# A change to a kernel

A Trainium2 kernel in Tile for eight cores. Each change is traced through the code before it is run; then its result is given, and at the end why.

## The inputs

From the reference program:

~~~python
kernel_name = 'mk_flamingo_gated_d1_seqx_r8_43eec0'
~~~

The reference program's inputs, by name, type and shape, before any split over the cores:

~~~text
x: bfloat16 [4, 256, 256]
ctx_1024: bfloat16 [4, 256, 128]
g_xattn: bfloat16 [1]
g_ffn: bfloat16 [1]
L0_xattn_in_proj_w: bfloat16 [256, 128]
L0_xattn_conv_w: bfloat16 [256, 1, 4]
L0_xattn_conv_b: bfloat16 [256]
L0_xattn_x_proj_w: bfloat16 [40, 256]
L0_xattn_dt_proj_w: bfloat16 [256, 8]
L0_xattn_dt_proj_b: bfloat16 [256]
L0_xattn_A_log: bfloat16 [256, 16]
L0_xattn_D: bfloat16 [256]
L0_ffn_gate_w: bfloat16 [32, 256]
L0_ffn_w_gate_proj: bfloat16 [32, 96, 256]
L0_ffn_w_up_proj: bfloat16 [32, 96, 256]
L0_ffn_w_down_proj: bfloat16 [32, 256, 96]
~~~

## The kernel

This version passes the check below.

~~~python
import dataclasses
import numpy as np
import ml_dtypes
import concourse.bass as bass
from concourse import mybir
from concourse.replica_groups import get_cc_xor_peer_info
AF = mybir.ActivationFunctionType
OP = mybir.AluOpType
BF = mybir.dt.bfloat16
F32 = mybir.dt.float32
FR = mybir.dt.float32r
GROUPS = [list(range(8))]
NEG = -3.0e38
def input_shard_spec():
    b = ("core_a", "core_b")
    e = ("core_a", "core_b", "hbm")
    return {
        "x": (b, "hbm", None),
        "ctx_1024": (b, None, None),
        "L0_xattn_dt_proj_w": ("hbm", None),
        "L0_xattn_dt_proj_b": ("hbm",),
        "L0_xattn_A_log": ("hbm", None),
        "L0_xattn_D": ("hbm",),
        "L0_ffn_w_gate_proj": (e, None, None),
        "L0_ffn_w_up_proj": (e, None, None),
        "L0_ffn_w_down_proj": (e, None, None),
    }
def _tup(p):
    return dataclasses.astuple(p) if dataclasses.is_dataclass(p) else tuple(p)
def _sel():
    c = np.zeros((64, 12, 128), np.float32)
    for j in range(24):
        m = j // 4
        for q in range(128):
            c[32 * (m % 2) + (j * 128 + q) // 96, (m // 2) * 4 + j % 4, q] = 1.0
    return c.astype(ml_dtypes.bfloat16)
def kernel(tc, ins, outs):
    nc = tc.nc
    out = outs[0]
    V, S, G, T = nc.vector, nc.scalar, nc.gpsimd, nc.tensor
    ET = mybir.EngineType
    seldram = nc.inline_tensor(_sel(), name="kselect")
    pid = nc.vector.partition_id()
    hid = pid % 2
    with tc.manual_schedule(engines={ET.PE, ET.Activation, ET.DVE, ET.Pool, ET.SP}):
        _body(tc, nc, ins, out, V, S, G, T, seldram, hid)
def _body(tc, nc, ins, out, V, S, G, T, seldram, hid):
    ET = mybir.EngineType
    with tc.sbuf_pool(name="sb", bufs=1) as sb:
        def t(shape, dt, name):
            return sb.tile(shape, dt, name=name)
        idt = t([128, 128], BF, "idt")
        gbt = t([128, 8], BF, "gbt")
        ctx = t([128, 2, 128], BF, "ctx")
        inw = t([128, 2, 128], BF, "inw")
        cw = t([128, 2, 4], BF, "cw")
        cb = t([128, 2], BF, "cb")
        xpw = t([40, 256], BF, "xpw")
        dtw = t([128, 8], BF, "dtw")
        dtb = t([128, 1], BF, "dtb")
        alog = t([128, 16], BF, "alog")
        dd = t([128, 1], BF, "dd")
        gx = t([128, 1], BF, "gx")
        gf = t([128, 1], BF, "gf")
        xt = t([128, 256], BF, "xt")
        gw = t([32, 256], BF, "gw")
        wgn = t([128, 3, 256], BF, "wgn")
        wun = t([128, 3, 256], BF, "wun")
        wdn = t([128, 2, 4, 96], BF, "wdn")
        sel = t([64, 12, 128], BF, "sel")
        V.memset(idt[:], 1.0)
        V.memset(gbt[:], 1.0)
        warm = t([128, 512], BF, "warm")
        V.memset(warm[:], 0.0)
        G.affine_select(out=idt[:], in_=idt[:], pattern=[[-1, 128]], compare_op=OP.is_equal, fill=0.0, base=0, channel_multiplier=1)
        D = nc.sync.dma_start
        D(out=alog[:], in_=ins["L0_xattn_A_log"][:, :])
        D(out=cw[:], in_=ins["L0_xattn_conv_w"][:].rearrange("(a p) o k -> p a (o k)", p=128))
        D(out=inw[:], in_=ins["L0_xattn_in_proj_w"][:].rearrange("(a p) d -> p a d", p=128))
        D(out=ctx[:], in_=ins["ctx_1024"][0].rearrange("(a p) d -> p a d", p=128))
        D(out=xpw[:], in_=ins["L0_xattn_x_proj_w"][:, :])
        D(out=dtw[:], in_=ins["L0_xattn_dt_proj_w"][:, :])
        D(out=cb[:], in_=ins["L0_xattn_conv_b"][:].rearrange("(a p) -> p a", p=128))
        D(out=dtb[:], in_=ins["L0_xattn_dt_proj_b"][:].unsqueeze(1))
        D(out=wgn[:], in_=ins["L0_ffn_w_gate_proj"][:].rearrange("e i h -> (e i) h").rearrange("(c p) h -> p c h", p=128))
        D(out=wun[:], in_=ins["L0_ffn_w_up_proj"][:].rearrange("e i h -> (e i) h").rearrange("(c p) h -> p c h", p=128))
        D(out=dd[:], in_=ins["L0_xattn_D"][:].unsqueeze(1))
        D(out=xt[:], in_=ins["x"][0])
        for hh in range(2):
            D(out=wdn[:, hh], in_=ins["L0_ffn_w_down_proj"][:].rearrange("e (a p) i -> a p e i", p=128)[hh])
        D(out=gx[:], in_=ins["g_xattn"][:].unsqueeze(0).to_broadcast([128, 1]))
        D(out=gf[:], in_=ins["g_ffn"][:].unsqueeze(0).to_broadcast([128, 1]))
        D(out=gw[:], in_=ins["L0_ffn_gate_w"][:, :])
        D(out=sel[:], in_=seldram[:, :, :])
        ident = idt[:]
        gb = gbt[:]
        mhalf = t([128, 1], F32, "mhalf")
        V.memset(mhalf[:], -0.5)
        ctxT = t([128, 260], FR, "ctxT")
        V.memset(ctxT[:, 0:4].bitcast(F32), 0.0)
        dA = [t([128, 2, 256], F32, f"dA{g}") for g in range(8)]
        for g in range(8):
            V.memset(dA[g][:, :, 0:1], 0.0)
        wgu = t([128, 2, 2, 384], BF, "wgu")
        wdt = t([128, 3, 256], BF, "wdt")
        wguA = t([128, 8, 2, 2, 384], BF, "wguA")
        wdA = t([128, 8, 3, 256], BF, "wdA")
        rx = t([128, 2, 128], BF, "rx")
        oall = t([128, 8, 256], BF, "oall")
        szT = t([128, 2, 128], BF, "szT")
        xs = t([128, 2, 256], FR, "xs")
        Brep = t([128, 256], BF, "Brep")
        Crep = t([128, 256], BF, "Crep")
        dsp = t([128, 256], FR, "dsp")
        du = t([128, 256], BF, "du")
        selA = t([128, 128, 16], FR, "selA")
        selI = t([128, 128, 16], BF, "selI")
        diagD = t([128, 128], FR, "diagD")
        xown = t([128, 256], FR, "xown")
        gwT = t([128, 2, 32], BF, "gwT")
        tgx = t([128, 1], F32, "tgx")
        tgf = t([128, 1], F32, "tgf")
        ysend = t([128, 2, 128], BF, "ysend")
        dbu = [None] * 8
        with tc.psum_pool(name="pf", bufs=1, reuse_waits="tile") as pf, tc.collective(
                replica_groups=GROUPS, shared_outs=[wguA[:], rx[:], wdA[:], oall[:]], sems=4) as cc:
            r_gu, r_y, r_wd, r_o = cc.sems
            bk = lambda i, shape, dt: pf.tile(shape, dt, name=f"bk{i}")
            pct = bk(0, [128, 256], BF)
            pwm = bk(1, [128, 512], F32)
            def dummy(n, w=512):
                for _ in range(n):
                    T.matmul(pwm[:, 0:w], lhsT=warm[:, 0:128], rhs=warm[:, 0:w], start=True, stop=True)
            dummy(7)
            apos = t([128, 16], F32, "apos")
            S.activation(apos[:], alog[:], AF.Exp)
            S.preload_act_table(AF.Silu)
            diag = t([128, 2, 4, 128], BF, "diag")
            for a, eng in ((0, V), (1, G)):
                for k in range(4):
                    eng.tensor_scalar(out=diag[:, a, k, :], in0=ident, scalar1=cw[:, a, k:k + 1], scalar2=None, op0=OP.mult)
            def mk_sel(g):
                G.tensor_tensor(out=selA[:, 32 * g:32 * g + 32], in0=ident[:, 32 * g:32 * g + 32].unsqueeze(2).to_broadcast([128, 32, 16]),
                                in1=apos[:].unsqueeze(1).to_broadcast([128, 32, 16]), op=OP.mult)
            mk_sel(0)
            G.tensor_copy(selI[:, 0:64], ident[:, 0:64].unsqueeze(2).to_broadcast([128, 64, 16]))
            mk_sel(1)
            G.tensor_copy(selI[:, 64:128], ident[:, 64:128].unsqueeze(2).to_broadcast([128, 64, 16]))
            mk_sel(2)
            mk_sel(3)
            G.affine_select(out=gbt[:], in_=gbt[:], pattern=[[-16, 8]], compare_op=OP.is_ge, fill=0.0, base=0, channel_multiplier=1)
            G.affine_select(out=gbt[:], in_=gbt[:], pattern=[[16, 8]], compare_op=OP.is_ge, fill=0.0, base=15, channel_multiplier=-1)
            wk = t([128, 2, 4, 128], FR, "wk")
            pw = [bk(2 + a, [128, 4, 128], F32) for a in range(2)]
            T.matmul(pw[0][:], lhsT=inw[:, 0, :], rhs=diag[:, 0], start=True, stop=True)
            for a in range(2):
                T.transpose(pct[:, a * 128:(a + 1) * 128], ctx[:, a, :], ident)
            T.matmul(pw[1][:], lhsT=inw[:, 1, :], rhs=diag[:, 1], start=True, stop=True)
            pm = bk(5, [128, 1024], BF)
            T.transpose(pm[0:8, 128:256], dtw[:], ident)
            for a in range(2):
                T.transpose(pm[:, a * 40:a * 40 + 40], xpw[:, a * 128:(a + 1) * 128], ident[0:40, 0:40])
            S.copy(wk[:, 0, 0:2], pw[0][:, 0:2])
            V.tensor_copy(wk[:, 0, 2:4], pw[0][:, 2:4])
            S.copy(ctxT[:, 3:259], pct[:])
            V.tensor_copy(wk[:, 1, 2:4], pw[1][:, 2:4])
            S.copy(wk[:, 1, 0:2], pw[1][:, 0:2])
            dtwT = t([8, 128], BF, "dtwT")
            V.tensor_copy(dtwT[:], pm[0:8, 128:256])
            px = [bk(4, [128, 256], F32), bk(7, [128, 256], F32)]
            for a in range(2):
                for k in range(4):
                    T.matmul(px[a][:], lhsT=wk[:, a, k, :], rhs=ctxT[:, k:k + 256], start=k == 0, stop=k == 3)
                S.activation(xs[:, a, :], px[a][:], AF.Silu, bias=cb[:, a:a + 1])
                if a == 0:
                    pd = bk(0, [128, 2, 128], F32)
                    for c in range(2):
                        T.matmul(pd[:, c, :], lhsT=xpw[0:8, c * 128:(c + 1) * 128], rhs=dtwT[:], start=True, stop=True)
            S.preload_act_table(AF.Softplus)
            wdp = t([128, 2, 128], FR, "wdp")
            V.tensor_copy(wdp[:], pd[:])
            wbc = t([128, 2, 2, 8, 16], FR, "wbc")
            for a in range(2):
                V.tensor_copy(wbc[:, a], pm[:, a * 40 + 8:a * 40 + 40].rearrange("p (s n) -> p s n", s=2).unsqueeze(2).to_broadcast([128, 2, 8, 16]))
            pdt = bk(6, [128, 256], F32)
            for a in range(2):
                T.matmul(pdt[:], lhsT=wdp[:, a, :], rhs=xs[:, a, :], start=a == 0, stop=a == 1)
            S.activation(dsp[:], pdt[:], AF.Softplus, bias=dtb[:, 0:1])
            S.preload_act_table(AF.Exp)
            pbc = bk(1, [128, 2, 256], F32)
            for s in range(2):
                for a in range(2):
                    T.matmul(pbc[:, s, :], lhsT=wbc[:, a, s].rearrange("p c n -> p (c n)"), rhs=xs[:, a, :], start=a == 0, stop=a == 1)
            pt = [None] * 3
            for i, src in enumerate((wgn, wun)):
                pt[i] = bk(2 + i, [128, 2, 384], BF)
                for hh in range(2):
                    for c in range(3):
                        T.transpose(pt[i][:, hh, c * 128:(c + 1) * 128], src[:, c, hh * 128:(hh + 1) * 128], ident)
            V.tensor_copy(xown[:], xs[:].bitcast(F32)[:, bass.ds(hid, 1), :].rearrange("p a f -> p (a f)"))
            V.tensor_copy(Brep[:], pbc[:, 0, :])
            V.tensor_copy(Crep[:], pbc[:, 1, :])
            V.tensor_tensor(out=du[:], in0=dsp[:].bitcast(F32), in1=xown[:].bitcast(F32), op=OP.mult)
            def mk_pa(g):
                pa = bk((7, 4, 1)[g % 3], [128, 2, 256], F32)
                for q in range(2):
                    k = 2 * g + q
                    T.matmul(pa[:, q, :], lhsT=selA[:, 8 * k:8 * k + 8, :].rearrange("p c n -> p (c n)"), rhs=dsp[:], start=True, stop=True)
                return pa
            def mk_pu(g):
                pu = bk((5, 0)[g % 2], [128, 2, 256], F32)
                for q in range(2):
                    k = 2 * g + q
                    T.matmul(pu[:, q, :], lhsT=selI[:, 8 * k:8 * k + 8, :].rearrange("p c n -> p (c n)"), rhs=du[:], start=True, stop=True)
                return pu
            pas, pus = {}, {}
            pas[0] = mk_pa(0)
            pus[0] = mk_pu(0)
            pus[1] = mk_pu(1)
            pas[1] = mk_pa(1)
            bB = Brep[:].unsqueeze(1).to_broadcast([128, 2, 256])
            bC = Crep[:].unsqueeze(1).to_broadcast([128, 2, 256])
            py = [bk((6, 2)[lh], [128, 128], F32) for lh in range(2)]
            dbu = [t([128, 2, 256], BF, f"dbu{g}") for g in range(8)]
            dub = [t([128, 2, 256], BF, f"dub{g}") for g in range(8)]
            hs = [t([128, 2, 256], BF, f"hs{g}") for g in range(8)]
            hc = [t([128, 2, 256], BF, f"hc{g}") for g in range(8)]
            S.activation(dA[0][:, :, 1:256], pas[0][:, :, 1:256], AF.Exp, scale=-1.0)
            V.tensor_copy(wgu[:, 0], pt[0][:])
            V.tensor_tensor(out=dbu[0][:], in0=pus[0][:], in1=bB, op=OP.mult)
            V.tensor_copy(wgu[:, 1], pt[1][:])
            cc.remote_dma_broadcast_einops(
                wguA[:].rearrange("p r a b c -> p r (a b c)"), wgu[:].rearrange("p a b c -> p (a b c)"), remote_sem=r_gu, repeat="R p f -> S p R f")
            st = t([128, 6], F32, "st")
            mv = t([128, 2], F32, "mv")
            rstd = t([128, 1], F32, "rstd")
            nmr = t([128, 1], F32, "nmr")
            pool_hc = (1, 3, 5)
            def hmul(g):
                (G if g in pool_hc else V).tensor_tensor(out=hc[g][:], in0=hs[g][:], in1=bC, op=OP.mult)
            def ymm(g):
                for lh in range(2):
                    for q in range(2):
                        k = 2 * g + q
                        T.matmul(py[lh][:, 8 * k:8 * k + 8], lhsT=hc[g][:, q, lh * 128:(lh + 1) * 128], rhs=gb, start=False, stop=k == 15, skip_group_check=True)
            for g in range(8):
                if g + 2 < 8:
                    pus[g + 2] = mk_pu(g + 2)
                    pas[g + 2] = mk_pa(g + 2)
                    S.copy(dub[g + 2][:], pus[g + 2][:])
                    G.tensor_tensor(out=dbu[g + 2][:], in0=dub[g + 2][:], in1=bB, op=OP.mult)
                if g + 1 < 8:
                    S.activation(dA[g + 1][:, :, 1:256], pas[g + 1][:, :, 1:256], AF.Exp, scale=-1.0)
                V.tensor_tensor_scan(out=hs[g][:].rearrange("p a b -> p (a b)"), data0=dA[g][:].rearrange("p a b -> p (a b)"),
                                     data1=dbu[g][:].rearrange("p a b -> p (a b)"), initial=0.0, op0=OP.mult, op1=OP.add)
                if g == 0:
                    V.tensor_tensor(out=dbu[1][:], in0=pus[1][:], in1=bB, op=OP.mult)
                    V.tensor_scalar(out=diagD[:], in0=ident, scalar1=dd[:, 0:1], scalar2=None, op0=OP.mult)
                    for lh in range(2):
                        T.matmul(py[lh][:], lhsT=xown[:, lh * 128:(lh + 1) * 128], rhs=diagD[:], start=True, stop=False, skip_group_check=True)
                if g >= 1:
                    hmul(g - 1)
                if g >= 2:
                    ymm(g - 2)
                if g == 1:
                    pwd = bk(3, [128, 3, 256], BF)
                    for hh in range(2):
                        for c in range(3):
                            T.transpose(pwd[:, c, hh * 128:(hh + 1) * 128], wdn[:, hh].rearrange("p e i -> p (e i)")[:, c * 128:(c + 1) * 128], ident)
                    S.copy(wdt[:], pwd[:])
                    V.bn_stats(st[:], xt[:])
                if g == 2:
                    V.bn_aggr(mv[:], st[:])
                if g == 3:
                    V.tensor_scalar(out=rstd[:], in0=mv[:, 1:2], scalar1=1e-5, scalar2=None, op0=OP.add)
                    G.tensor_tensor(out=rstd[:], in0=rstd[:], in1=mhalf[:], op=OP.pow)
                if g == 5:
                    V.tensor_scalar(out=nmr[:], in0=mv[:, 0:1], scalar1=rstd[:, 0:1], scalar2=-1.0, op0=OP.mult, op1=OP.mult)
                if g == 6:
                    szb = t([128, 256], BF, "szb")
                    S.activation(szb[:], xt[:], AF.Silu, bias=nmr[:, 0:1], scale=rstd[:, 0:1])
                    S.activation(tgx[:], gx[:], AF.Tanh)
                    S.activation(tgf[:], gf[:], AF.Tanh)
                    pms = bk(3, [128, 1024], BF)
                    for a in range(2):
                        T.transpose(pms[:, a * 128:(a + 1) * 128], szb[:, a * 128:(a + 1) * 128], ident)
                    for a in range(2):
                        T.transpose(pms[:, 512 + a * 32:544 + a * 32], gw[:, a * 128:(a + 1) * 128], ident[0:32, 0:32])
                    S.activation(szT[:].rearrange("p a c -> p (a c)"), pms[:, 0:256], AF.Copy, scale=tgx[:, 0:1])
                    S.copy(gwT[:].rearrange("p a c -> p (a c)"), pms[:, 512:576])
            hmul(7)
            ymm(6)
            ymm(7)
            pwm = bk(7, [128, 512], F32)
            dummy(9)
            for lh in range(2):
                V.tensor_tensor(out=ysend[:, lh, :], in0=py[lh][:], in1=szT[:, lh, :], op=OP.mult)
            for arm in tc.SwitchCoreId([ET.Pool], n=128):
                lg = arm.logical
                for dst_h in ((lg % 2) ^ 1, lg % 2):
                    p = get_cc_xor_peer_info(lg, dst_h ^ (lg % 2), node_id_4=arm.node_id_4)
                    pid_, rid_, mask_ = _tup(p)
                    cc.remote_dma(rx[:, lg % 2, :], ysend[:, dst_h, :], remote_sem=r_y, pid=pid_, routing_id=rid_, dma_engine_mask=mask_)
            cc.remote_dma_broadcast_einops(wdA[:].rearrange("p r a c -> p r (a c)"), wdt[:].rearrange("p a c -> p (a c)"), remote_sem=r_wd, repeat="R p f -> S p R f")
            cc.wait_inc(r_gu, 16, acquire=[wguA[:]])
            cc.wait_inc(r_y, 32, acquire=[rx[:]])
            x1 = t([128, 256], F32, "x1")
            V.tensor_tensor(out=x1[:], in0=xt[:], in1=rx[:].rearrange("p a c -> p (a c)"), op=OP.add)
            st2 = t([128, 6], F32, "st2")
            mv2 = t([128, 2], F32, "mv2")
            rs2 = t([128, 1], F32, "rs2")
            V.bn_stats(st2[:], x1[:])
            V.bn_aggr(mv2[:], st2[:])
            V.tensor_scalar(out=rs2[:], in0=mv2[:, 1:2], scalar1=1e-5, scalar2=None, op0=OP.add)
            G.tensor_tensor(out=rs2[:], in0=rs2[:], in1=mhalf[:], op=OP.pow)
            xn = t([128, 256], BF, "xn")
            V.tensor_scalar(out=xn[:], in0=x1[:], scalar1=mv2[:, 0:1], scalar2=rs2[:, 0:1], op0=OP.subtract, op1=OP.mult)
            pxn = bk(3, [128, 1024], BF)
            for a in range(2):
                T.transpose(pxn[:, a * 128:(a + 1) * 128], xn[:, a * 128:(a + 1) * 128], ident)
            xnT = t([128, 2, 128], BF, "xnT")
            V.tensor_copy(xnT[:].rearrange("p a c -> p (a c)"), pxn[:, 0:256])
            po = bk(0, [128, 256], F32)
            lg = bk(6, [128, 4, 128], F32)
            for a in range(2):
                T.matmul(lg[:, 0, 0:32], lhsT=xnT[:, a, :], rhs=gwT[:, a, :], start=a == 0, stop=a == 1)
            lgs = lg[:, 0, 0:32]
            mx = t([128, 8], F32, "mx")
            V.max(mx[:], lgs)
            nhm = t([128, 1], F32, "nhm")
            V.tensor_scalar(out=nhm[:], in0=mx[:, 0:1], scalar1=-0.5, scalar2=None, op0=OP.mult)
            lgm = t([128, 32], F32, "lgm")
            V.match_replace(lgm[:], mx[:], lgs, NEG)
            th = t([128, 32], F32, "th")
            S.activation(th[:], lgs, AF.Tanh, bias=nhm[:, 0:1], scale=0.5)
            om = t([128, 32], F32, "om")
            V.tensor_scalar(out=om[:], in0=th[:], scalar1=-1.0, scalar2=1.0, op0=OP.mult, op1=OP.add)
            V.reciprocal(om[:], om[:])
            ex = t([128, 32], F32, "ex")
            V.scalar_tensor_tensor(out=ex[:], in0=th[:], scalar=1.0, in1=om[:], op0=OP.add, op1=OP.mult)
            em = t([128, 32], F32, "em")
            ssum = t([128, 1], F32, "ssum")
            V.scalar_tensor_tensor(out=em[:], in0=lgm[:], scalar=NEG, in1=ex[:], op0=OP.is_equal, op1=OP.mult, accum_out=ssum[:])
            rsum = t([128, 1], F32, "rsum")
            V.reciprocal(rsum[:], ssum[:])
            wts = t([128, 2, 32], BF, "wts")
            V.tensor_scalar(out=wts[:], in0=em[:].unsqueeze(1).to_broadcast([128, 2, 32]), scalar1=rsum[:, 0:1], scalar2=tgf[:, 0:1], op0=OP.mult, op1=OP.mult)
            wtT = t([64, 128], BF, "wtT")
            sgs, t1s, wbs = {}, {}, {}
            def gu(m):
                pg = bk((5, 7)[m % 2], [128, 4, 128], F32)
                pu2 = bk((1, 4)[m % 2], [128, 4, 128], F32)
                for i, pp in enumerate((pg, pu2)):
                    for q in range(4):
                        j = 4 * m + q
                        r, c = j // 3, j % 3
                        for hh in range(2):
                            T.matmul(pp[:, q, :], lhsT=wguA[:, r, i, hh, c * 128:(c + 1) * 128], rhs=xnT[:, hh, :], start=hh == 0, stop=hh == 1)
                sg = sb.tile([128, 4, 128], BF, name="sg", bufs=3)
                S.activation(sg[:], pg[:], AF.Silu)
                t1s[m] = sb.tile([128, 4, 128], BF, name="t1", bufs=6)
                V.tensor_tensor(out=t1s[m][:], in0=pu2[:], in1=sg[:], op=OP.mult)
            def wb(m):
                pwb = [bk((2, 6)[i], [128, 4, 128], F32) for i in range(2)]
                for q in range(4):
                    for i in range(2):
                        T.matmul(pwb[i][:, q, :], lhsT=sel[32 * i:32 * i + 32, 2 * m + q, :], rhs=wtT[32 * i:32 * i + 32, :], start=True, stop=True)
                for i in range(2):
                    wbs[m + i] = sb.tile([128, 4, 128], BF, name="wb", bufs=4)
                    S.copy(wbs[m + i][:], pwb[i][:])
            def down(m):
                hT = sb.tile([128, 4, 128], BF, name="hT", bufs=3)
                (G if m in (1, 2, 3) else V).tensor_tensor(out=hT[:], in0=t1s[m][:], in1=wbs[m][:], op=OP.mult)
                for q in range(4):
                    j = 4 * m + q
                    r, c = j // 3, j % 3
                    T.matmul(po[:], lhsT=hT[:, q, :], rhs=wdA[:, r, c, :], start=j == 0, stop=j == 23)
            cc.wait_inc(r_wd, 16, acquire=[wdA[:]])
            gu(0)
            gu(1)
            gu(2)
            T.transpose(pxn[0:64, 256:384], wts[:].rearrange("p a e -> p (a e)"), ident)
            V.tensor_copy(wtT[:], pxn[0:64, 256:384])
            wb(0)
            gu(3)
            down(0)
            wb(2)
            gu(4)
            down(1)
            gu(5)
            down(2)
            wb(4)
            down(3)
            down(4)
            down(5)
            osend = t([128, 256], BF, "osend")
            V.tensor_tensor(out=osend[:], in0=po[:], in1=x1[:], op=OP.add)
            cc.remote_dma_broadcast_einops(oall[:], osend[:], remote_sem=r_o, repeat="R p f -> S p R f")
            cc.wait_inc(r_o, 16, acquire=[oall[:]])
        for b in range(4):
            eng = nc.sync if b % 2 == 0 else nc.scalar
            eng.dma_start(out=out[b].rearrange("(r p) f -> p r f", p=128), in_=oall[:, 2 * b:2 * b + 2, :])
~~~

## The check

Each version is built for the chip and then run in the instruction-level simulator with its race detector on. The run must end, and the outputs must be finite and agree with the reference within bounds. A version can fail by a data race, a semaphore race, a deadlock, NaN or inf, wrong values, a read of memory that it has not written, or a refusal by the build. The simulator fills memory that was never written with NaN and refuses most reads of bytes that still belong to an earlier tile. Tile gives a tile its slot at its first write; tiles of one tag take their slots in the order in which the code first writes them, while other ready work may be reordered; a deadlock over slots is found when the kernel is built. The race detector takes semaphore waits and drains, with what follows from them, as order. Queue order serves between TensorE's matmuls and transposes, except in the row-tile case below; on another engine it does not order a compute instruction's write after an earlier compute instruction's read, whatever the distance. It also counts as data races, when nothing orders them, two engines on one PSUM bank and 32-partition quadrant, reads included; two matmuls from different row tiles of one tiling mode into one bank and quadrant; and two Pool instructions in which different Q7 cores both read or both write the same 16 partitions, the cores being counted from each operand's start partition. A wait on an engine's compute instruction covers its earlier compute instructions. Most reads of SBUF or PSUM bytes last written under another tensor's name are refused, padding included.

## Change 1, to the kernel above

~~~diff
--- before.py
+++ after.py
@@ -81,11 +81,11 @@
         D(out=xpw[:], in_=ins["L0_xattn_x_proj_w"][:, :])
         D(out=dtw[:], in_=ins["L0_xattn_dt_proj_w"][:, :])
         D(out=cb[:], in_=ins["L0_xattn_conv_b"][:].rearrange("(a p) -> p a", p=128))
+        D(out=xt[:], in_=ins["x"][0])
         D(out=dtb[:], in_=ins["L0_xattn_dt_proj_b"][:].unsqueeze(1))
         D(out=wgn[:], in_=ins["L0_ffn_w_gate_proj"][:].rearrange("e i h -> (e i) h").rearrange("(c p) h -> p c h", p=128))
         D(out=wun[:], in_=ins["L0_ffn_w_up_proj"][:].rearrange("e i h -> (e i) h").rearrange("(c p) h -> p c h", p=128))
         D(out=dd[:], in_=ins["L0_xattn_D"][:].unsqueeze(1))
-        D(out=xt[:], in_=ins["x"][0])
         for hh in range(2):
             D(out=wdn[:, hh], in_=ins["L0_ffn_w_down_proj"][:].rearrange("e (a p) i -> a p e i", p=128)[hh])
         D(out=gx[:], in_=ins["g_xattn"][:].unsqueeze(0).to_broadcast([128, 1]))
@@ -131,43 +131,41 @@
             def dummy(n, w=512):
                 for _ in range(n):
                     T.matmul(pwm[:, 0:w], lhsT=warm[:, 0:128], rhs=warm[:, 0:w], start=True, stop=True)
-            dummy(7)
+            dummy(6)
             apos = t([128, 16], F32, "apos")
             S.activation(apos[:], alog[:], AF.Exp)
             S.preload_act_table(AF.Silu)
             diag = t([128, 2, 4, 128], BF, "diag")
-            for a, eng in ((0, V), (1, G)):
+            for a in range(2):
                 for k in range(4):
-                    eng.tensor_scalar(out=diag[:, a, k, :], in0=ident, scalar1=cw[:, a, k:k + 1], scalar2=None, op0=OP.mult)
-            def mk_sel(g):
+                    V.tensor_scalar(out=diag[:, a, k, :], in0=ident, scalar1=cw[:, a, k:k + 1], scalar2=None, op0=OP.mult)
+            G.tensor_copy(selI[:, 0:64], ident[:, 0:64].unsqueeze(2).to_broadcast([128, 64, 16]))
+            G.tensor_copy(selI[:, 64:128], ident[:, 64:128].unsqueeze(2).to_broadcast([128, 64, 16]))
+            for g in range(4):
                 G.tensor_tensor(out=selA[:, 32 * g:32 * g + 32], in0=ident[:, 32 * g:32 * g + 32].unsqueeze(2).to_broadcast([128, 32, 16]),
                                 in1=apos[:].unsqueeze(1).to_broadcast([128, 32, 16]), op=OP.mult)
-            mk_sel(0)
-            G.tensor_copy(selI[:, 0:64], ident[:, 0:64].unsqueeze(2).to_broadcast([128, 64, 16]))
-            mk_sel(1)
-            G.tensor_copy(selI[:, 64:128], ident[:, 64:128].unsqueeze(2).to_broadcast([128, 64, 16]))
-            mk_sel(2)
-            mk_sel(3)
             G.affine_select(out=gbt[:], in_=gbt[:], pattern=[[-16, 8]], compare_op=OP.is_ge, fill=0.0, base=0, channel_multiplier=1)
             G.affine_select(out=gbt[:], in_=gbt[:], pattern=[[16, 8]], compare_op=OP.is_ge, fill=0.0, base=15, channel_multiplier=-1)
             wk = t([128, 2, 4, 128], FR, "wk")
-            pw = [bk(2 + a, [128, 4, 128], F32) for a in range(2)]
-            T.matmul(pw[0][:], lhsT=inw[:, 0, :], rhs=diag[:, 0], start=True, stop=True)
+            pw = [[bk((2, 3, 4, 6)[2 * a + c], [128, 2, 128], F32) for c in range(2)] for a in range(2)]
+            for c in range(2):
+                T.matmul(pw[0][c][:], lhsT=inw[:, 0, :], rhs=diag[:, 0, 2 * c:2 * c + 2], start=True, stop=True)
             for a in range(2):
                 T.transpose(pct[:, a * 128:(a + 1) * 128], ctx[:, a, :], ident)
-            T.matmul(pw[1][:], lhsT=inw[:, 1, :], rhs=diag[:, 1], start=True, stop=True)
+            for c in range(2):
+                T.matmul(pw[1][c][:], lhsT=inw[:, 1, :], rhs=diag[:, 1, 2 * c:2 * c + 2], start=True, stop=True)
             pm = bk(5, [128, 1024], BF)
             T.transpose(pm[0:8, 128:256], dtw[:], ident)
             for a in range(2):
                 T.transpose(pm[:, a * 40:a * 40 + 40], xpw[:, a * 128:(a + 1) * 128], ident[0:40, 0:40])
-            S.copy(wk[:, 0, 0:2], pw[0][:, 0:2])
-            V.tensor_copy(wk[:, 0, 2:4], pw[0][:, 2:4])
+            S.copy(wk[:, 0, 0:2], pw[0][0][:])
+            V.tensor_copy(wk[:, 0, 2:4], pw[0][1][:])
             S.copy(ctxT[:, 3:259], pct[:])
-            V.tensor_copy(wk[:, 1, 2:4], pw[1][:, 2:4])
-            S.copy(wk[:, 1, 0:2], pw[1][:, 0:2])
+            V.tensor_copy(wk[:, 1, 2:4], pw[1][1][:])
+            S.copy(wk[:, 1, 0:2], pw[1][0][:])
             dtwT = t([8, 128], BF, "dtwT")
             V.tensor_copy(dtwT[:], pm[0:8, 128:256])
-            px = [bk(4, [128, 256], F32), bk(7, [128, 256], F32)]
+            px = [bk(7, [128, 256], F32), bk(2, [128, 256], F32)]
             for a in range(2):
                 for k in range(4):
                     T.matmul(px[a][:], lhsT=wk[:, a, k, :], rhs=ctxT[:, k:k + 256], start=k == 0, stop=k == 3)
@@ -193,14 +191,27 @@
                     T.matmul(pbc[:, s, :], lhsT=wbc[:, a, s].rearrange("p c n -> p (c n)"), rhs=xs[:, a, :], start=a == 0, stop=a == 1)
             pt = [None] * 3
             for i, src in enumerate((wgn, wun)):
-                pt[i] = bk(2 + i, [128, 2, 384], BF)
+                pt[i] = bk(3 + i, [128, 2, 384], BF)
                 for hh in range(2):
                     for c in range(3):
                         T.transpose(pt[i][:, hh, c * 128:(c + 1) * 128], src[:, c, hh * 128:(hh + 1) * 128], ident)
+            st = t([128, 6], F32, "st")
+            mv = t([128, 2], F32, "mv")
+            rstd = t([128, 1], F32, "rstd")
+            nmr = t([128, 1], F32, "nmr")
+            V.bn_stats(st[:], xt[:])
             V.tensor_copy(xown[:], xs[:].bitcast(F32)[:, bass.ds(hid, 1), :].rearrange("p a f -> p (a f)"))
+            V.bn_aggr(mv[:], st[:])
             V.tensor_copy(Brep[:], pbc[:, 0, :])
+            V.tensor_scalar(out=rstd[:], in0=mv[:, 1:2], scalar1=1e-5, scalar2=None, op0=OP.add)
+            G.tensor_tensor(out=rstd[:], in0=rstd[:], in1=mhalf[:], op=OP.pow)
+            G.tensor_scalar(out=diagD[:], in0=ident, scalar1=dd[:, 0:1], scalar2=None, op0=OP.mult)
+            V.tensor_copy(wgu[:, 0], pt[0][:])
+            V.tensor_copy(wgu[:, 1], pt[1][:])
+            cc.remote_dma_broadcast_einops(
+                wguA[:].rearrange("p r a b c -> p r (a b c)"), wgu[:].rearrange("p a b c -> p (a b c)"), remote_sem=r_gu, repeat="R p f -> S p R f")
+            V.tensor_tensor(out=du[:], in0=dsp[:].bitcast(F32), in1=xown[:].bitcast(F32), op=OP.mult)
             V.tensor_copy(Crep[:], pbc[:, 1, :])
-            V.tensor_tensor(out=du[:], in0=dsp[:].bitcast(F32), in1=xown[:].bitcast(F32), op=OP.mult)
             def mk_pa(g):
                 pa = bk((7, 4, 1)[g % 3], [128, 2, 256], F32)
                 for q in range(2):
@@ -214,27 +225,34 @@
                     T.matmul(pu[:, q, :], lhsT=selI[:, 8 * k:8 * k + 8, :].rearrange("p c n -> p (c n)"), rhs=du[:], start=True, stop=True)
                 return pu
             pas, pus = {}, {}
+            bB = Brep[:].unsqueeze(1).to_broadcast([128, 2, 256])
+            bC = Crep[:].unsqueeze(1).to_broadcast([128, 2, 256])
+            dbu = [t([128, 2, 256], BF, f"dbu{g}") for g in range(8)]
+            dub = [None] * 2 + [t([128, 2, 256], BF, f"dub{g}") for g in range(2, 8)]
+            hs = [t([128, 2, 256], BF, f"hs{g}") for g in range(8)]
+            hc = [t([128, 2, 256], BF, f"hc{g}") for g in range(8)]
+            def mk_dA(g):
+                S.activation(dA[g][:, :, 1:256], pas[g][:, :, 1:256], AF.Exp, scale=-1.0)
+            def mk_dub(g):
+                S.copy(dub[g][:], pus[g][:])
+            def mk_dbu(g):
+                G.tensor_tensor(out=dbu[g][:], in0=dub[g][:], in1=bB, op=OP.mult)
             pas[0] = mk_pa(0)
             pus[0] = mk_pu(0)
             pus[1] = mk_pu(1)
             pas[1] = mk_pa(1)
-            bB = Brep[:].unsqueeze(1).to_broadcast([128, 2, 256])
-            bC = Crep[:].unsqueeze(1).to_broadcast([128, 2, 256])
+            pas[2] = mk_pa(2)
+            mk_dA(0)
+            V.tensor_tensor(out=dbu[0][:], in0=pus[0][:], in1=bB, op=OP.mult)
+            V.tensor_scalar(out=nmr[:], in0=mv[:, 0:1], scalar1=rstd[:, 0:1], scalar2=-1.0, op0=OP.mult, op1=OP.mult)
+            pus[2] = mk_pu(2)
             py = [bk((6, 2)[lh], [128, 128], F32) for lh in range(2)]
-            dbu = [t([128, 2, 256], BF, f"dbu{g}") for g in range(8)]
-            dub = [t([128, 2, 256], BF, f"dub{g}") for g in range(8)]
-            hs = [t([128, 2, 256], BF, f"hs{g}") for g in range(8)]
-            hc = [t([128, 2, 256], BF, f"hc{g}") for g in range(8)]
-            S.activation(dA[0][:, :, 1:256], pas[0][:, :, 1:256], AF.Exp, scale=-1.0)
-            V.tensor_copy(wgu[:, 0], pt[0][:])
-            V.tensor_tensor(out=dbu[0][:], in0=pus[0][:], in1=bB, op=OP.mult)
-            V.tensor_copy(wgu[:, 1], pt[1][:])
-            cc.remote_dma_broadcast_einops(
-                wguA[:].rearrange("p r a b c -> p r (a b c)"), wgu[:].rearrange("p a b c -> p (a b c)"), remote_sem=r_gu, repeat="R p f -> S p R f")
-            st = t([128, 6], F32, "st")
-            mv = t([128, 2], F32, "mv")
-            rstd = t([128, 1], F32, "rstd")
-            nmr = t([128, 1], F32, "nmr")
+            for lh in range(2):
+                T.matmul(py[lh][:], lhsT=xown[:, lh * 128:(lh + 1) * 128], rhs=diagD[:], start=True, stop=False, skip_group_check=True)
+            mk_dub(2)
+            mk_dbu(2)
+            mk_dA(1)
+            mk_dA(2)
             pool_hc = (1, 3, 5)
             def hmul(g):
                 (G if g in pool_hc else V).tensor_tensor(out=hc[g][:], in0=hs[g][:], in1=bC, op=OP.mult)
@@ -244,39 +262,27 @@
                         k = 2 * g + q
                         T.matmul(py[lh][:, 8 * k:8 * k + 8], lhsT=hc[g][:, q, lh * 128:(lh + 1) * 128], rhs=gb, start=False, stop=k == 15, skip_group_check=True)
             for g in range(8):
-                if g + 2 < 8:
-                    pus[g + 2] = mk_pu(g + 2)
-                    pas[g + 2] = mk_pa(g + 2)
-                    S.copy(dub[g + 2][:], pus[g + 2][:])
-                    G.tensor_tensor(out=dbu[g + 2][:], in0=dub[g + 2][:], in1=bB, op=OP.mult)
-                if g + 1 < 8:
-                    S.activation(dA[g + 1][:, :, 1:256], pas[g + 1][:, :, 1:256], AF.Exp, scale=-1.0)
                 V.tensor_tensor_scan(out=hs[g][:].rearrange("p a b -> p (a b)"), data0=dA[g][:].rearrange("p a b -> p (a b)"),
                                      data1=dbu[g][:].rearrange("p a b -> p (a b)"), initial=0.0, op0=OP.mult, op1=OP.add)
                 if g == 0:
                     V.tensor_tensor(out=dbu[1][:], in0=pus[1][:], in1=bB, op=OP.mult)
-                    V.tensor_scalar(out=diagD[:], in0=ident, scalar1=dd[:, 0:1], scalar2=None, op0=OP.mult)
-                    for lh in range(2):
-                        T.matmul(py[lh][:], lhsT=xown[:, lh * 128:(lh + 1) * 128], rhs=diagD[:], start=True, stop=False, skip_group_check=True)
                 if g >= 1:
                     hmul(g - 1)
                 if g >= 2:
                     ymm(g - 2)
-                if g == 1:
+                if g + 3 < 8:
+                    pus[g + 3] = mk_pu(g + 3)
+                    pas[g + 3] = mk_pa(g + 3)
+                    mk_dub(g + 3)
+                    mk_dbu(g + 3)
+                    mk_dA(g + 3)
+                if g == 2:
                     pwd = bk(3, [128, 3, 256], BF)
                     for hh in range(2):
                         for c in range(3):
                             T.transpose(pwd[:, c, hh * 128:(hh + 1) * 128], wdn[:, hh].rearrange("p e i -> p (e i)")[:, c * 128:(c + 1) * 128], ident)
                     S.copy(wdt[:], pwd[:])
-                    V.bn_stats(st[:], xt[:])
-                if g == 2:
-                    V.bn_aggr(mv[:], st[:])
-                if g == 3:
-                    V.tensor_scalar(out=rstd[:], in0=mv[:, 1:2], scalar1=1e-5, scalar2=None, op0=OP.add)
-                    G.tensor_tensor(out=rstd[:], in0=rstd[:], in1=mhalf[:], op=OP.pow)
                 if g == 5:
-                    V.tensor_scalar(out=nmr[:], in0=mv[:, 0:1], scalar1=rstd[:, 0:1], scalar2=-1.0, op0=OP.mult, op1=OP.mult)
-                if g == 6:
                     szb = t([128, 256], BF, "szb")
                     S.activation(szb[:], xt[:], AF.Silu, bias=nmr[:, 0:1], scale=rstd[:, 0:1])
                     S.activation(tgx[:], gx[:], AF.Tanh)
@@ -327,17 +333,58 @@
             lgs = lg[:, 0, 0:32]
             mx = t([128, 8], F32, "mx")
             V.max(mx[:], lgs)
+            pgs, pu2s, t1s, wbs, hTs = {}, {}, {}, {}, {}
+            def gu(m):
+                pgs[m] = bk((5, 7)[m % 2], [128, 4, 128], F32)
+                pu2s[m] = bk((1, 4)[m % 2], [128, 4, 128], F32)
+                for i, pp in enumerate((pgs[m], pu2s[m])):
+                    for q in range(4):
+                        j = 4 * m + q
+                        r, c = j // 3, j % 3
+                        for hh in range(2):
+                            T.matmul(pp[:, q, :], lhsT=wguA[:, r, i, hh, c * 128:(c + 1) * 128], rhs=xnT[:, hh, :], start=hh == 0, stop=hh == 1)
+            sgs = {}
+            def silu(m):
+                sgs[m] = sb.tile([128, 4, 128], BF, name="sg", bufs=3)
+                S.activation(sgs[m][:], pgs[m][:], AF.Silu)
+            def t1(m):
+                t1s[m] = sb.tile([128, 4, 128], BF, name="t1", bufs=6)
+                V.tensor_tensor(out=t1s[m][:], in0=pu2s[m][:], in1=sgs[m][:], op=OP.mult)
+            pwbs = {}
+            def wb(m):
+                for i in range(2):
+                    pwbs[m + i] = bk((2, 6)[i], [128, 4, 128], F32)
+                for q in range(4):
+                    for i in range(2):
+                        T.matmul(pwbs[m + i][:, q, :], lhsT=sel[32 * i:32 * i + 32, 2 * m + q, :], rhs=wtT[32 * i:32 * i + 32, :], start=True, stop=True)
+            def wbc_(m):
+                wbs[m] = sb.tile([128, 4, 128], BF, name="wb", bufs=4)
+                S.copy(wbs[m][:], pwbs[m][:])
+            def hmulT(m):
+                hTs[m] = sb.tile([128, 4, 128], BF, name="hT", bufs=4)
+                V.tensor_tensor(out=hTs[m][:], in0=t1s[m][:], in1=wbs[m][:], op=OP.mult)
+            def down(m):
+                for q in range(4):
+                    j = 4 * m + q
+                    r, c = j // 3, j % 3
+                    T.matmul(po[:], lhsT=hTs[m][:, q, :], rhs=wdA[:, r, c, :], start=j == 0, stop=j == 23)
+            gu(0)
+            gu(1)
             nhm = t([128, 1], F32, "nhm")
             V.tensor_scalar(out=nhm[:], in0=mx[:, 0:1], scalar1=-0.5, scalar2=None, op0=OP.mult)
             lgm = t([128, 32], F32, "lgm")
             V.match_replace(lgm[:], mx[:], lgs, NEG)
             th = t([128, 32], F32, "th")
             S.activation(th[:], lgs, AF.Tanh, bias=nhm[:, 0:1], scale=0.5)
+            silu(0)
             om = t([128, 32], F32, "om")
             V.tensor_scalar(out=om[:], in0=th[:], scalar1=-1.0, scalar2=1.0, op0=OP.mult, op1=OP.add)
             V.reciprocal(om[:], om[:])
             ex = t([128, 32], F32, "ex")
             V.scalar_tensor_tensor(out=ex[:], in0=th[:], scalar=1.0, in1=om[:], op0=OP.add, op1=OP.mult)
+            silu(1)
+            t1(0)
+            gu(2)
             em = t([128, 32], F32, "em")
             ssum = t([128, 1], F32, "ssum")
             V.scalar_tensor_tensor(out=em[:], in0=lgm[:], scalar=NEG, in1=ex[:], op0=OP.is_equal, op1=OP.mult, accum_out=ssum[:])
@@ -346,51 +393,39 @@
             wts = t([128, 2, 32], BF, "wts")
             V.tensor_scalar(out=wts[:], in0=em[:].unsqueeze(1).to_broadcast([128, 2, 32]), scalar1=rsum[:, 0:1], scalar2=tgf[:, 0:1], op0=OP.mult, op1=OP.mult)
             wtT = t([64, 128], BF, "wtT")
-            sgs, t1s, wbs = {}, {}, {}
-            def gu(m):
-                pg = bk((5, 7)[m % 2], [128, 4, 128], F32)
-                pu2 = bk((1, 4)[m % 2], [128, 4, 128], F32)
-                for i, pp in enumerate((pg, pu2)):
-                    for q in range(4):
-                        j = 4 * m + q
-                        r, c = j // 3, j % 3
-                        for hh in range(2):
-                            T.matmul(pp[:, q, :], lhsT=wguA[:, r, i, hh, c * 128:(c + 1) * 128], rhs=xnT[:, hh, :], start=hh == 0, stop=hh == 1)
-                sg = sb.tile([128, 4, 128], BF, name="sg", bufs=3)
-                S.activation(sg[:], pg[:], AF.Silu)
-                t1s[m] = sb.tile([128, 4, 128], BF, name="t1", bufs=6)
-                V.tensor_tensor(out=t1s[m][:], in0=pu2[:], in1=sg[:], op=OP.mult)
-            def wb(m):
-                pwb = [bk((2, 6)[i], [128, 4, 128], F32) for i in range(2)]
-                for q in range(4):
-                    for i in range(2):
-                        T.matmul(pwb[i][:, q, :], lhsT=sel[32 * i:32 * i + 32, 2 * m + q, :], rhs=wtT[32 * i:32 * i + 32, :], start=True, stop=True)
-                for i in range(2):
-                    wbs[m + i] = sb.tile([128, 4, 128], BF, name="wb", bufs=4)
-                    S.copy(wbs[m + i][:], pwb[i][:])
-            def down(m):
-                hT = sb.tile([128, 4, 128], BF, name="hT", bufs=3)
-                (G if m in (1, 2, 3) else V).tensor_tensor(out=hT[:], in0=t1s[m][:], in1=wbs[m][:], op=OP.mult)
-                for q in range(4):
-                    j = 4 * m + q
-                    r, c = j // 3, j % 3
-                    T.matmul(po[:], lhsT=hT[:, q, :], rhs=wdA[:, r, c, :], start=j == 0, stop=j == 23)
-            cc.wait_inc(r_wd, 16, acquire=[wdA[:]])
-            gu(0)
-            gu(1)
-            gu(2)
+            t1(1)
             T.transpose(pxn[0:64, 256:384], wts[:].rearrange("p a e -> p (a e)"), ident)
             V.tensor_copy(wtT[:], pxn[0:64, 256:384])
             wb(0)
+            silu(2)
+            wbc_(0)
+            wbc_(1)
+            t1(2)
             gu(3)
+            hmulT(0)
+            silu(3)
+            hmulT(1)
+            t1(3)
             down(0)
+            gu(4)
             wb(2)
-            gu(4)
+            silu(4)
+            wbc_(2)
+            wbc_(3)
+            t1(4)
             down(1)
+            hmulT(2)
             gu(5)
+            hmulT(3)
+            silu(5)
+            wb(4)
+            t1(5)
             down(2)
-            wb(4)
+            wbc_(4)
+            wbc_(5)
             down(3)
+            hmulT(4)
+            hmulT(5)
             down(4)
             down(5)
             osend = t([128, 256], BF, "osend")
~~~

### Trace

1. The hunks, in order.
   - Loads: `D(out=xt[:], ...)` moves up the SP queue.
   - Setup: `dummy(6)`. `diag` is all on V, and `selI` is written before `selA` on G. `pw` becomes four tiles in bk2, bk3, bk4, bk6; `px` moves to bk7 and bk2.
   - Middle: `pt` moves to bk3 and bk4. `bn_stats`, `bn_aggr`, the `rstd` pow, the `wgu` copies and the gate/up broadcast move earlier; `diagD` goes to G.
   - Scan prologue: `mk_dA`, `mk_dub`, `mk_dbu`; group 2 is prefetched and `nmr` moves up.
   - Scan loop: prefetch distance goes from g+2 to g+3; `pwd` moves to g == 2 and the `szb` block to g == 5.
   - Expert helpers are split into `gu`, `silu`, `t1`, `wb`, `wbc_`, `hmulT`, `down`; tag hT gets bufs=4.
   - Expert schedule: the old block goes, including `cc.wait_inc(r_wd, 16, acquire=[wdA[:]])`, and a new order is written.

2. Loads. `xt` is written whole by one DMA, and its first reader is now `V.bn_stats(st[:], xt[:])`. Tile derives the wait from that write. Closed.

3. Setup operands. G no longer writes `diag`. `selA` needs `apos`, written by `S.activation(apos[:], alog[:], AF.Exp)` earlier in the code. `selI` reads `ident` only. `G.tensor_scalar(out=diagD[:], in0=ident, scalar1=dd[:, 0:1], ...)` has only SBUF operands, so Pool's lack of a PSUM port does not matter. `dd` comes from a DMA. Closed.

4. PSUM tags up to the scan. Does any bank's new order close a cycle?
   - bk2: pw[0][0], px[1], py[1]. The first px[1] matmul needs `S.copy(wk[:, 0, 0:2], pw[0][0][:])`, which is written before it. py[1] needs the Silu read of px[1], also earlier.
   - bk3: pw[0][1], pt[0], pwd, pms, pxn. pwd waits on `V.tensor_copy(wgu[:, 0], pt[0][:])`, now ahead of the scan.
   - bk4: pw[1][0], pt[1], pa(1), pa(4), pa(7). pa(1) needs `V.tensor_copy(wgu[:, 1], pt[1][:])`, now written before `mk_pa(1)`.
   - bk6: pw[1][1], pdt, py[0]. The readers of pw[1][1] and pdt precede.
   - bk7: px[0], pa(0), pa(3), pa(6), pwm. bk1: pwm, pbc, pa(2); the Brep and Crep copies precede `mk_pa(2)`.
   - bk5: pm, pu(0), pu(2). `mk_pu(2)` follows `V.tensor_tensor(out=dbu[0][:], in0=pus[0][:], ...)`. bk0: pct, pd, pu(1).
   Each [128, 2, 128] F32 pw tile is 1 KiB, within a bank. No cycle.

5. Scan loop by hand.
   - g = 0: the scan uses dA[0] and dbu[0]; then `dbu[1]` reads pus[1]. mk_pu(3) on bk0 follows that read, and mk_pa(3) on bk7 follows mk_dA(0).
   - g = 1: scan 1, hmul(0); mk_pu(4) on bk5 follows mk_dub(2), and mk_pa(4) on bk4 follows mk_dA(1).
   - g = 2: hmul(1) on G, ymm(0); pu(5) on bk0 after mk_dub(3), pa(5) on bk1 after mk_dA(2).
   - g = 4: pu(7), pa(7). g = 5 to 7: no prefetch.
   All eight dbu and dA are produced: dbu 0 and 1 on V, dbu 2 to 7 on G. `dub[0]` and `dub[1]` are None and are never indexed. Column 0 of each dA is still memset. Closed.

6. The py group. Each lh opens with start=True into `py[lh][:]`, a whole-tile matmul in its own bank, before the first ymm at g = 2. The Trainium skill's page on PSUM says a first_mm matmul clears the bits over the whole bank in the written quadrants. bk6 and bk2 hold no other open group at that time. Closed.

7. Moved statistics and send. `rstd` goes V, then G pow, then `nmr` on V, then `szb` at g = 5, each by tile dependency. The gate/up broadcast reads `wgu` after both copies. Its wait `cc.wait_inc(r_gu, 16, acquire=[wguA[:]])` lies outside the hunks and still precedes `gu(0)`. `wdt` is copied at g == 2, before the `r_wd` broadcast. Closed.

8. Expert slots.
   - gu(2) takes bk5 and bk1: silu(0) and t1(0) are written before it. gu(3) takes bk7 and bk4: silu(1) and t1(1) precede. gu(4) follows silu(2) and t1(2); gu(5) follows silu(3) and t1(3).
   - wb(2) rewrites bk2 and bk6 after wbc_(0) and wbc_(1); wb(4) after wbc_(2) and wbc_(3). For wb(0), bk6 was `lg`, read by V.max, match_replace and Tanh, all earlier.
   - sg, bufs 3: sg(3) needs t1(0) done. wb, bufs 4: wbs[4] needs hmulT(0). hT, bufs 4: hTs[4] needs down(0), hTs[5] needs down(1). All precede.
   - Indices: `2 * m + q` for m = 0, 2, 4 gives 0..3, 4..7, 8..11, as `_sel` builds them.
   The one extra hT buffer is 1 KiB per partition. No deadlock here.

9. Waits that went with the removed block. The old schedule began with `cc.wait_inc(r_wd, 16, acquire=[wdA[:]])` followed by `gu(0)`. Does the new text carry that wait anywhere? The added lines hold `gu`, `silu`, `t1`, `wb`, `wbc_`, `hmulT` and `down` calls, and no `wait_inc`. The unchanged lines hold waits on r_gu, r_y and r_o only. The hunk offsets agree as well: +6 after the loop hunk (283 to 289) and +6 at 327 to 333, so no unprinted line hides it. The wait on r_wd is gone.

10. What follows from that. `wdA` is filled by eight cores through `cc.remote_dma_broadcast_einops(wdA[:]..., remote_sem=r_wd, ...)`. The reader is `T.matmul(po[:], lhsT=hTs[m][:, q, :], rhs=wdA[:, r, c, :], ...)`; for j = 0 it reads r = 0, c = 0, and for j = 23 it reads r = 7, c = 2. Can another wait order those writes before the reads? r_gu counts the gate/up broadcasts, sent earlier. r_y counts the y sends, issued before the wd broadcast on each sender. The Trainium skill's DMA page says two DMAs through one engine are not ordered and that the completion semaphore is the ordering available, so neither wait reaches the wd writes. r_o is waited on after the downs.

11. Which form appears? The sends leave each core before its r_y wait, and down(0) comes after LayerNorm, routing and four gu calls, so the bytes would probably have landed. NaN from unfilled memory is then less likely than the detector's finding of unordered remote writes against PE reads. A local dependency on this core's own broadcast, if any is drawn, would not cover the seven peers' writes. Whether the builder itself objects to an unacquired shared tile or an unwaited semaphore is not in the printed lines.

12. Weighing. Banks, tags, the scan order and the expert slots all close. One fault remains and it holds on every schedule: nothing orders the peers' writes of `wdA` before the `down` matmuls. A data race on `wdA` is forecast; a read of unwritten bytes or a build refusal ranks behind it.

Verdict before the run: it fails with a data race (chance of passing: 4 in 100).

### Result

The version failed with a data race.

~~~text
concourse.bass_interp.WorkerRaceCondition: Worker process crashed during simulation: 1 (exit code 1), 2 (exit code 1), 4 (exit code 1), 5 (exit code 1), 6 (exit code 1), 7 (exit code 1), 8 (exit code 1)
Worker 1 raised bass_rust.RaceCondition: Multi-core race on wdA_166: prior op issued by core 0, current op issued by core 0 (detected on core 0)
READ(wdA_166) without proper synchronization with prior op WRITE(wdA_166) that updates collective_2_88 to 10, but this READ only waited on collective_2_88 >= 0.
Prior Instruction I-741 :  PL RemoteDMABroadcastHostgenTriggerAnt wait:S[DMAHOSTGEN2_88]>=16 out=[dt.bfloat16@wdA_166_set:[[6144, 128], [1, 6144]]] in=[dt.bfloat16@wdt_164_set:[[768, 128], [1, 768]]] contiguous_bytes=1536 remote_sem=103 remote_sem_name=collective_2_88 local_sem_update=SyncUpdate(sync_type='semaphore', id=117, ant_name='DMAHOSTGEN0_88', update_mode='sem-add-imm', update_value=16, update_reg=None) src_stride_d=0 src_stride_i=262144 src_stride_j=0 dst_stride_s=1536 dst_stride_i=262144 dst_stride_j=0 dim_i=128 dim_j=1 dst_shared=False cce=0 cce_dtype=0 replica_group_size=8 port_pe [cut]
Current Instruction I-893 :  PE Matmult wait:S[DMAHOSTGEN0_88]>=32 out=[dt.float32@bk0_760_set:[[256, 128], [1, 256]]] in=[dt.bfloat16@wdA_166_set:[[6144, 128], [1, 256]], dt.bfloat16@hT_885_set:[[512, 128], [1, 128]]] start_tensor_calc=True stop_tensor_calc=False tile_size=(128, 128) tile_position=(0, 0) ldweights=False  layer=timed_kernel
Prior Instruction Traceback:
File "kernel.py", line 46, in kernel
_body(tc, nc, ins, out, V, S, G, T, seldram, hid)
File "kernel.py", line 310, in _body
cc.remote_dma_broadcast_einops(wdA[:].rearrange("p r a c -> p r (a c)"), wdt[:].rearrange("p a c -> p (a c)"), remote_sem=r_wd, repeat="R p f -> S p R f")
~~~

## Trying a fix

Steps 9 and 10 found this fault. The message ties to them: the READ of wdA_166 by PE I-893, the first down matmul into bk0, waited on collective_2_88 >= 0, while the prior op, core 0's broadcast I-741 issued at line 310, updates that semaphore to 10. The removed r_wd wait must return before the downs.

~~~diff
--- before.py
+++ after.py
@@ -369,4 +369,5 @@
                     r, c = j // 3, j % 3
                     T.matmul(po[:], lhsT=hTs[m][:, q, :], rhs=wdA[:, r, c, :], start=j == 0, stop=j == 23)
+            cc.wait_inc(r_wd, 16, acquire=[wdA[:]])
             gu(0)
             gu(1)
~~~

The restored line announces 16 on r_wd, 2 from each of eight senders, and every later read of wdA then waits for it. It executes nothing itself, so the new gu, silu and wb order stays and no engine is held. No space or slot changes. The remaining risk is a second fault that the early stop hid, for instance in the rearranged banks or the Pool instructions of the setup; steps 4 to 8 give no sign of one. Chance of passing: 87 in 100.

The patched version passed the check.

The run confirms that the restored `r_wd` wait was what the downs lacked, and the check found no second fault behind it; the patched version was not run on a chip. The patch cures the fault: the count of 16 covers all eight senders. It gives up nothing the change set out to do.

## Why change 1 failed

As called in this kernel, `cc.wait_inc` only declares a count: a core's reads of a remotely filled buffer here wait for the count only if an earlier call names that buffer in `acquire=`. Before the change, the call ahead of `gu(0)` did this for every read of `wdA`; change 1 removed it. A chip could be harmed too: nothing printed holds `down(0)` until every sender's `wdt` has landed in `wdA`, so it could multiply bytes that are not yet the weights. How often that would happen was not measured.

The trace in hindsight. The forecast was right, and for the right cause. Step 9 decided it by listing the wait that left with the removed block; step 10 showed that `r_gu` and `r_y` cannot stand in.

Step 12 spoke of the peers' writes; the reported pair is core 0's own broadcast into its own `wdA`, equally unordered. Step 11's "before its r_y wait" gives the wait a place in time that it does not have: as called in this kernel, `wait_inc` holds no engine. The result settles step 11's doubt about the builder, which accepted the missing acquire. The patched version's pass agrees with steps 4, 5 and 8.

To carry over. When a rewritten schedule drops a block, list every `wait_inc` in it and check that each buffer filled by remote writes is still acquired, with its full count, before its first read.
